# A change to a kernel

A Trainium2 kernel in raw Bass. Each change is traced through the code before it is run; then its result is given, and at the end why.

## The inputs

From the reference program:

~~~python
kernel_name = 'mk_adaln_d1_jaxref_r8_b8add2'
~~~

The reference program's inputs, by name, type and shape:

~~~text
L0_attn_x: float32 [8, 512, 128]
L0_attn_W_in: float32 [256, 128]
L0_attn_conv_w: float32 [128, 3]
L0_attn_W_x: float32 [96, 128]
L0_attn_W_dt: float32 [128, 64]
L0_attn_b_dt: float32 [128]
L0_attn_A_log: float32 [128, 16]
L0_attn_D_param: float32 [128]
L0_attn_W_C: float32 [128, 16]
L0_attn_W_out: float32 [128, 128]
L0_ffn_gate_w: float32 [2, 128]
L0_ffn_w1: float32 [2, 128, 512]
L0_ffn_b1: float32 [2, 512]
L0_ffn_w2: float32 [2, 512, 128]
L0_ffn_b2: float32 [2, 128]
L0_ffn_sw1: float32 [128, 512]
L0_ffn_sb1: float32 [512]
L0_ffn_sw2: float32 [512, 128]
L0_ffn_sb2: float32 [128]
L0_c: float32 [8, 128]
L0_wmod: float32 [128, 768]
~~~

## The kernel

This version passes the check below. Parts that the changes do not touch are left out, as marked.

~~~python
from contextlib import ExitStack
import numpy as np
import concourse.bass as bass
from concourse import mybir
FP32 = mybir.dt.float32
FP32R = mybir.dt.float32r
BF16 = mybir.dt.bfloat16
ALU = mybir.AluOpType
ACT = mybir.ActivationFunctionType
AX = mybir.AxisListType.X
BATCH, T, D = 8, 512, 128
STATES, RANK, HIDDEN, EXPERTS = 16, 64, 512, 2
NETS = EXPERTS + 1
CHUNKS = T // 128
HCH = HIDDEN // 128
TILES = NETS * HCH
PER_UNIT = 2
UNITS = STATES // PER_UNIT
ADDS = UNITS - 1
HALF = 32
LN_EPS, DT_EPS, GATE_FLOOR = 1e-5, 1e-5, 0.25
RING = 4
G_RING = 3
COLS = {}
# ... lines 25 to 29 left out
N_COLS = _at
SLOT_TILES = [[2], [3, 4], [5], [6, 7], [8], [9, 10], [11], [0, 1]]
MASK_AFTER = SLOT_TILES[0][-1]
assert MASK_AFTER < HCH - 1 and sorted(sum(SLOT_TILES, [])) == list(range(TILES))
MISC_ORDER = [("c", -1), ("o", -1), ("dt", 1), ("x2t", -1), ("b", 1), ("xn2t", -1), ("gate", -1)]
def adaln_kernel(nc, x, xT, cols, wsq, wmod, wlow, w1, w2, sel, ident, outT):
    ctx = ExitStack()
    with ctx:
        def sb(name, shape, dt=FP32):
            return ctx.enter_context(nc.sbuf_tensor(name, shape, dt))
        def sem(name):
            return ctx.enter_context(nc.semaphore(name))
        cols_sb = sb("cols_sb", [128, N_COLS])
        wsq_sb = sb("wsq_sb", [128, 4 * D])
        wmod_sb = sb("wmod_sb", [128, 6 * D])
        wlow_sb = sb("wlow_sb", [RANK, 4 * D])
        w1_sb = sb("w1_sb", [128, NETS, HIDDEN])
        w2_sb = sb("w2_sb", [128, NETS, HCH, D])
        sel_in = sb("sel_in", [128, STATES])
        ident_sb = sb("ident_sb", [128, 128])
        ident_bf = sb("ident_bf", [128, 128], BF16)
        sel_sb = sb("sel_sb", [128, STATES, 128], FP32R)
        m_dt = sb("m_dt", [128, D])
        m_c = sb("m_c", [128, D])
        a_pos = sb("a_pos", [128, STATES])
        a_neg = sb("a_neg", [128, STATES])
        b2_sum = sb("b2_sum", [128, 1])
        b2_gb = sb("b2_gb", [128, BATCH])
        c_silu = sb("c_silu", [128, BATCH])
        mod = sb("mod", [128, 6, BATCH])
        g_sign = sb("g_sign", [128, 2, BATCH])
        g_size = sb("g_size", [128, 2, BATCH])
        ones_col = sb("ones_col", [128, 1])
        half_neg = sb("half_neg", [128, BATCH * CHUNKS])
        eps_row = sb("eps_row", [128, CHUNKS])
        def col(name, i=0, n=1):
            return cols_sb[:, COLS[name][0] + i:COLS[name][0] + i + n]
        w_xc, w_z = wsq_sb[:, 0:D], wsq_sb[:, D:2 * D]
# ... lines 68 to 85 left out
        x2_norm, x2_tok = x_norm[:, 0], x_tok[:, 0]
# ... lines 87 to 90 left out
        dt_abs = sb("dt_abs", [128, T])
        dt_log = sb("dt_log", [128, T])
        dt_pos = sb("dt_pos", [128, T])
        x2_two = sb("x2_two", [128, 2, CHUNKS, 128])
        b_stats = sb("b_stats", [128, CHUNKS, 6])
        b_mv = sb("b_mv", [128, CHUNKS, 2])
        b_var = sb("b_var", [128, CHUNKS])
        b_rstd = sb("b_rstd", [128, CHUNKS])
        mean_two = sb("mean_two", [128, CHUNKS])
        neg_mean = sb("neg_mean", [128, CHUNKS])
        b_shift = sb("b_shift", [128, CHUNKS])
        h2 = sb("h2", [128, NETS, T])
        g_max = sb("g_max", [128, CHUNKS])
        g_sub = sb("g_sub", [128, CHUNKS, EXPERTS])
        g_exp = sb("g_exp", [128, CHUNKS, EXPERTS])
        g_den = sb("g_den", [128, CHUNKS])
        g_inv = sb("g_inv", [128, CHUNKS])
        g_prob = sb("g_prob", [128, CHUNKS, EXPERTS])
        g_first = sb("g_first", [128, CHUNKS], BF16)
        g_ring = sb("g_ring", [128, G_RING, T])
        net_sb = sb("net_sb", [128, T])
        out_sb = sb("out_sb", [128, T])
        bank = ctx.enter_context(nc.psum_tensor("bank", [128, 8, 512], FP32))
        misc = bank[:, 7, :]
        net_out = bank[:, 6, :]
        ld_cols, ld_wsq, ld_wmod, ld_wlow = sem("ld_cols"), sem("ld_wsq"), sem("ld_wmod"), sem("ld_wlow")
        ld_w1, ld_w2, ld_sel, ld_ident, ld_xT = sem("ld_w1"), sem("ld_w2"), sem("ld_sel"), sem("ld_ident"), sem("ld_xT")
        ld_x = [sem("ld_x_0"), sem("ld_x_1"), sem("ld_x_2_3"), sem("ld_x_4_5"), sem("ld_x_6_7")]
# ... lines 119 to 126 left out
        zs_done, xs_done = sem("zs_done"), sem("xs_done")
        b_mm, b_hi, b_lo, dt_mm = sem("b_mm"), sem("b_hi"), sem("b_lo"), sem("dt_mm")
        dt_act, dt_relu, dt_done, u_done = sem("dt_act"), sem("dt_relu"), sem("dt_done"), sem("u_done")
        b_cast, decay_done, bu_done, scan_done = sem("b_cast"), sem("decay_done"), sem("bu_done"), sem("scan_done")
        units_added, sum_done = sem("units_added"), sem("sum_done")
        c_mm, cs_done, y_done, o_mm, attn_done, x2_done = (sem("c_mm"), sem("cs_done"), sem("y_done"), sem("o_mm"),
                                                           sem("attn_done"), sem("x2_done"))
        x2t_mm, b_stats_done, b_mv_done = sem("x2t_mm"), sem("b_stats_done"), sem("b_mv_done")
        x2_tok_done = sem("x2_tok_done")
        b_var_done, b_rstd_done, b_norm_done = sem("b_var_done"), sem("b_rstd_done"), sem("b_norm_done")
        xn2t_mm, h2_done = sem("xn2t_mm"), sem("h2_done")
        gate_mm, gate_dve, gate_exp = sem("gate_mm"), sem("gate_dve"), sem("gate_exp")
        mask_mm, first_done, second_done = sem("mask_mm"), sem("first_done"), sem("second_done")
        net_scaled = sem("net_scaled")
        hid_mm, hid_done, net_mm = sem("hid_mm"), sem("hid_done"), sem("net_mm")
        out_done, stored = sem("out_done"), sem("stored")
        MISC_FREED = {"b": (b_lo, 1, 1), "gate": (gate_dve, 6, 2), "c": (cs_done, 1, 1), "o": (attn_done, 1, 1),
                      "dt": (dt_act, 3, 1), "x2t": (x2_tok_done, 1, 1),
                      "xn2t": (h2_done, 1, 1)}
        def seq(tile, b):
            return tile[:, bass.ds(b * T, T)]
        def settled(eng):
            eng.wait_ge(consts_set, 4)
        def hidden_bank(parity, t):
            return bank[:, 4 + (parity + t + (t > MASK_AFTER)) % 2]
        def mask_bank(parity):
            return bank[:, 4 + (parity + MASK_AFTER + 1) % 2]
        def units_released(i, k):
            k -= RING
            if k < 0:
                i, k = i - 1, k + UNITS
            return ADDS * i + max(k, 1)
        def stages(i):
            if not isinstance(i, int):
                return dict.fromkeys(("prepare", "scan", "mix", "experts"), True)
            return {n: 0 <= i + o < BATCH for n, o in
                    (("prepare", 1), ("scan", 0), ("mix", -1), ("experts", -2))}
        FIRST_LOOPED, END_LOOPED = 3, BATCH - 1
        GROUPS = [(0, 1), (1, 2), (2, 4), (4, 6), (6, 8)]
        assert GROUPS[-1][1] == BATCH
        def run_steps(eng, step):
            for i in range(FIRST_LOOPED):
                step(i, i % 2)
            with eng.Fori(0, (END_LOOPED - FIRST_LOOPED) // 2) as q:
                for half in range(2):
                    step(FIRST_LOOPED + half + 2 * q, (FIRST_LOOPED + half) % 2)
            for i in range(END_LOOPED, BATCH + 2):
                step(i, i % 2)
        block = ctx.enter_context(nc.Block())
        @block.sync
        def _(sp):
            x_v = x.rearrange("b (c p) d -> p b c d", p=128)
            for (first, end), loaded in zip(GROUPS, ld_x):
                sp.dma_start(x_tok[:, first:end], x_v[:, first:end]).then_inc(loaded, 16)
                if first == 0:
                    sp.dma_start(ident_sb[:], ident).then_inc(ld_ident, 16)
                    sp.dma_start(wsq_sb[:], wsq).then_inc(ld_wsq, 16)
            sp.dma_start(wlow_sb[:], wlow).then_inc(ld_wlow, 16)
            sp.dma_start(x_res[:], xT).then_inc(ld_xT, 16)
            sp.dma_start(w1_sb[:], w1).then_inc(ld_w1, 16)
            sp.dma_start(w2_sb[:], w2).then_inc(ld_w2, 16)
            with sp.Fori(0, BATCH) as b:
                sp.wait_ge(out_done, b + 1)
                sp.dma_start(outT[:, bass.ds(b * T, T)], out_sb[:]).then_inc(stored, 16)
            sp.wait_ge(stored, 16 * BATCH)
        @block.tensor
        def _(pe):
            pe.wait_ge(ld_wmod, 16)
            pe.wait_ge(cond_done, 1)
            for m in range(6):
                last = nc.tensor.matmul(bank[:, 2, m * BATCH:(m + 1) * BATCH], wmod_sb[:, m * D:(m + 1) * D], c_silu[:],
                                        start=True, stop=True)
            last.then_inc(mod_mm, 1)
            def transposes(b, par, normalised, count):
                pe.wait_ge(normalised, count)
                if not isinstance(b, int) or b >= 2:
                    pe.wait_ge(a_h_done, b - 1)
                for c in range(CHUNKS):
                    last = nc.tensor.transpose(bank[:, 4 + par, c * 128:(c + 1) * 128], x_norm[:, par, c], ident_sb[:])
                last.then_inc(a_xt_done, 1)
            def project(b, par):
                pe.wait_ge(a_h_done, b + 1)
                if not isinstance(b, int) or b >= 2:
                    pe.wait_ge(conv_done, 2 * b - 2)
                nc.tensor.matmul(bank[:, 6 + par], w_xc, h1[:, par], start=True, stop=True).then_inc(xc_mm, 1)
                if not isinstance(b, int) or b >= 2:
                    pe.wait_ge(zs_done, b - 1)
                nc.tensor.matmul(bank[:, par], w_z, h1[:, par], start=True, stop=True).then_inc(z_mm, 1)
            pe.wait_ge(ld_ident, 16)
            transposes(0, 0, a_norm_done, CHUNKS)
            pe.wait_ge(ld_wlow, 16)
            nc.tensor.matmul(bank[:, 3, 0:D], wlow_sb[:, 0:D], wlow_sb[:, D:2 * D], start=True, stop=True)
            nc.tensor.matmul(bank[:, 3, D:2 * D], wlow_sb[:, 2 * D:3 * D], wlow_sb[:, 3 * D:4 * D],
                             start=True, stop=True).then_inc(low_mm, 1)
            pe.wait_ge(ld_wsq, 16)
            transposes(1, 1, a_norm_done, 2 * CHUNKS)
            project(0, 0)
            def pair(q):
                b = 2 * q + 1
                transposes(b + 1, 0, a_norm_done, CHUNKS * (q + 3))
                project(b, 1)
                transposes(b + 2, 1, a_norm_pool, 2 * (q + 1))
                project(b + 1, 0)
            with pe.Fori(0, BATCH // 2 - 2) as q:
                pair(q)
            pe.wait_ge(mod_done, 1)
            pe.wait_ge(low_done, 2)
            pe.wait_ge(xs_done, 1)
            nc.tensor.matmul(bank[:, 2], w_b, seq(xs_all, 0), start=True, stop=True).then_inc(b_mm, 1)
            nc.tensor.matmul(bank[:, 3], m_dt[:], seq(xs_all, 0), start=True, stop=True).then_inc(dt_mm, 1)
            pair(BATCH // 2 - 2)
            project(BATCH - 1, 1)
            pe.wait_ge(zs_done, BATCH)
            pe.wait_ge(dt_relu, 1)
            pe.wait_ge(dt_act, 1)
            pe.wait_ge(sel_done, 1)
            pe.wait_ge(ident_done, 1)
            pe.wait_ge(ld_w1, 16)
            pe.wait_ge(ld_w2, 16)
            def misc_free(user, i):
                names = [n for n, _ in MISC_ORDER]
                at = names.index(user)
                if isinstance(i, int):
                    for n, (name, o) in enumerate(MISC_ORDER):
                        done = min(max(i + o + (n < at), 0), BATCH)
                        if done and name != user:
                            s, per, read = MISC_FREED[name]
                            pe.wait_ge(s, per * (done - 1) + read)
                else:
                    name, o = MISC_ORDER[at - 1]
                    s, per, read = MISC_FREED[name]
                    pe.wait_ge(s, per * (i + o - (at == 0)) + read)
            def step(i, par):
                on = stages(i)
                p, j, f = i + 1, i - 1, i - 2
                def hidden(b, parity, t):
                    if t == 0:
                        pe.wait_ge(h2_done, b + 1)
                    if t == min(HCH, MASK_AFTER + 2):
                        pe.wait_ge(first_done, b + 1)
                    if t == 2 * HCH:
                        pe.wait_ge(second_done, b + 1)
                    n = TILES * b + t - (t != MASK_AFTER + 1)
                    if not isinstance(b, int) or n > 0:
                        pe.wait_ge(hid_done, n)
                    e, m = divmod(t, HCH)
                    nc.tensor.matmul(hidden_bank(parity, t), w1_sb[:, e, m * 128:(m + 1) * 128], h2[:, e],
                                     start=True, stop=True).then_inc(hid_mm, 1)
                def output(b, t):
                    e, m = divmod(t, HCH)
                    if t == 0 and (not isinstance(b, int) or b > 0):
                        pe.wait_ge(net_scaled, b)
                    pe.wait_ge(hid_done, TILES * b + t + 1)
                    nc.tensor.matmul(net_out, w2_sb[:, e, m], g_ring[:, t % G_RING],
                                     start=(t == 0), stop=(t == TILES - 1)).then_inc(net_mm, 1)
                def experts_tiles(b, parity, k):
                    for t in SLOT_TILES[k]:
                        hidden(b, parity, t)
                        if t:
                            output(b, t - 1)
                    if t == TILES - 1:
                        output(b, t)
                for k in range(UNITS):
                    if on["scan"]:
# ... lines 291 to 295 left out
                        for s in range(PER_UNIT):
                            last = nc.tensor.matmul(bank[:, PER_UNIT * (k % 2) + s], sel_sb[:, PER_UNIT * k + s],
                                                    b_two[:, par], start=True, stop=True)
                        last.then_inc(b_cast, 1)
                    if k == 1 and on["mix"]:
                        misc_free("c", i)
                        nc.tensor.matmul(misc, m_c[:], seq(xs_all, j), start=True, stop=True).then_inc(c_mm, 1)
                    if k == 2 and on["mix"]:
                        misc_free("o", i)
                        pe.wait_ge(y_done, j + 1)
                        nc.tensor.matmul(misc, w_out, y_sb, start=True, stop=True).then_inc(o_mm, 1)
                    if k == 3 and on["prepare"]:
                        if isinstance(i, int) and i == 0:
                            pe.wait_ge(conv_done, 2 * BATCH)
                            pe.wait_ge(xs_done, BATCH)
                        misc_free("dt", i)
                        nc.tensor.matmul(misc, m_dt[:], seq(xs_all, p), start=True, stop=True).then_inc(dt_mm, 1)
                    if k == 4 and on["mix"]:
                        misc_free("x2t", i)
                        pe.wait_ge(x2_done, j + 1)
                        for c in range(CHUNKS):
                            last = nc.tensor.transpose(misc[:, c * 128:(c + 1) * 128], x2_two[:, 1 - par, c], ident_sb[:])
                        last.then_inc(x2t_mm, 1)
                    if k == 5 and on["prepare"]:
                        misc_free("b", i)
                        nc.tensor.matmul(misc, w_b, seq(xs_all, p), start=True, stop=True).then_inc(b_mm, 1)
                    if k == 7 and on["mix"]:
                        misc_free("gate", i)
                        for c in range(CHUNKS):
                            last = nc.tensor.matmul(misc[:, EXPERTS * c:EXPERTS * (c + 1)], h2[:, 0, c * 128:(c + 1) * 128],
                                                    col("gate", 0, EXPERTS), start=True, stop=True)
                        last.then_inc(gate_mm, 1)
                    if k < UNITS - 1 and on["experts"]:
                        experts_tiles(f, par, k)
                    if k == 6 and on["mix"]:
                        misc_free("xn2t", i)
                        pe.wait_ge(b_norm_done, CHUNKS * j + CHUNKS)
                        for c in range(CHUNKS):
                            last = nc.tensor.transpose(misc[:, c * 128:(c + 1) * 128], x2_norm[:, c], ident_sb[:])
                        last.then_inc(xn2t_mm, 1)
                    if k == 0 and on["experts"]:
                        pe.wait_ge(hid_done, TILES * f + MASK_AFTER)
                        pe.wait_ge(gate_dve, 6 * f + 6)
                        mask = mask_bank(par)
                        for c in range(CHUNKS):
                            last = nc.tensor.matmul(mask[:, c * 128:(c + 1) * 128],
                                                    g_first[:, c:c + 1].to_broadcast([128, 128]), ident_bf[:],
                                                    start=True, stop=True)
                        last.then_inc(mask_mm, 1)
                    if k == UNITS - 1 and on["mix"]:
                        experts_tiles(j, 1 - par, k)
            run_steps(pe, step)
        @block.scalar
        def _(act):
            act.dma_start(cols_sb[:], cols).then_inc(ld_cols, 16)
            act.dma_start(wmod_sb[:], wmod).then_inc(ld_wmod, 16)
            act.dma_start(sel_in[:], sel).then_inc(ld_sel, 16)
            act.wait_ge(ld_cols, 16)
            nc.scalar.activation(c_silu[:], col("c", 0, BATCH), ACT.Silu).then_inc(cond_done, 1)
            act.wait_ge(ld_sel, 16)
            nc.scalar.activation(sel_sb[:], sel_in[:].unsqueeze(2).to_broadcast([128, STATES, 128]), ACT.Copy).then_inc(sel_done, 1)
            def modulate(b, par):
                act.wait_ge(a_xt_done, b + 1)
                if not isinstance(b, int) or b >= 2:
                    act.wait_ge(z_mm, b - 1)
                settled(act)
                nc.scalar.activation(h1[:, par], bank[:, 4 + par], ACT.Identity, bias=mod[:, 0, bass.ds(b, 1)],
                                     scale=mod[:, 1, bass.ds(b, 1)]).then_inc(a_h_done, 1)
            def middle_tap_and_z(b, par):
                act.wait_ge(xc_mm, b + 1)
                if not isinstance(b, int) or b >= 2:
                    act.wait_ge(xs_done, b - 1)
                nc.scalar.activation(conv[:, par], bank[:, 6 + par], ACT.Copy, scale=col("conv", 1)).then_inc(conv_mid, 1)
                act.wait_ge(z_mm, b + 1)
                settled(act)
                nc.scalar.activation(seq(zs_all, b), bank[:, par], ACT.Silu).then_inc(zs_done, 1)
            def silu_conv(b, par):
                act.wait_ge(conv_done, 2 * b + 2)
                settled(act)
                nc.scalar.activation(seq(xs_all, b), conv[:, par], ACT.Silu).then_inc(xs_done, 1)
            def split_b(p, par, projected):
                act.wait_ge(b_mm, p + 1)
                nc.scalar.activation(b_two[:, par], projected, ACT.Copy).then_inc(b_hi, 1)
            def dt_parts(p, projected):
                act.wait_ge(dt_mm, p + 1)
                if not isinstance(p, int) or p > 0:
                    act.wait_ge(dt_done, p)
                nc.scalar.activation(dt_pos[:], projected, ACT.Relu, bias=col("b_dt")).then_inc(dt_relu, 1)
                nc.scalar.activation(dt_abs[:], projected, ACT.Abs, bias=col("b_dt")).then_inc(dt_act, 1)
            def dt_logarithm(p):
                act.wait_ge(dt_act, 3 * p + 1)
                nc.scalar.activation(dt_abs[:], dt_abs[:], ACT.Exp, scale=-1.0).then_inc(dt_act, 1)
                act.wait_ge(dt_act, 3 * p + 2)
                nc.scalar.activation(dt_log[:], dt_abs[:], ACT.Ln, bias=ones_col[:]).then_inc(dt_act, 1)
            def decays(i, k, par):
                if k == 0:
                    act.wait_ge(dt_done, i + 1)
                n = UNITS * i + k - RING + 1
                if not isinstance(i, int) or n > 0:
                    act.wait_ge(scan_done, n)
                for s in range(PER_UNIT):
                    n = PER_UNIT * k + s
                    last = nc.scalar.activation(a_ring[:, k % RING, s, 1:T], dt_two[:, par, 1:T], ACT.Exp,
                                                scale=a_neg[:, n:n + 1])
                last.then_inc(decay_done, 1)
            act.wait_ge(mod_done, 1)
            modulate(0, 0)
            modulate(1, 1)
            middle_tap_and_z(0, 0)
            def pair(q):
                b = 2 * q + 1
                modulate(b + 1, 0)
                middle_tap_and_z(b, 1)
                silu_conv(b - 1, 0)
                modulate(b + 2, 1)
                middle_tap_and_z(b + 1, 0)
                silu_conv(b, 1)
            with act.Fori(0, BATCH // 2 - 2) as q:
                pair(q)
            split_b(0, 0, bank[:, 2])
            pair(BATCH // 2 - 2)
            middle_tap_and_z(BATCH - 1, 1)
            silu_conv(BATCH - 2, 0)
            dt_parts(0, bank[:, 3])
            silu_conv(BATCH - 1, 1)
            nc.scalar.preload_act_table_set("natural_log_exp_and_others")
            dt_logarithm(0)
            nc.scalar.activation(a_pos[:], col("a_log", 0, STATES), ACT.Exp).then_inc(a_exp_done, 1)
            act.wait_ge(a_exp_done, 1)
            nc.scalar.activation(a_neg[:], a_pos[:], ACT.Copy, scale=-1.0).then_inc(a_done, 1)
            act.wait_ge(a_done, 1)
            act.wait_ge(consts_set, 4)
            decays(0, 0, 0)
            def step(i, par):
                on = stages(i)
                p, j, f = i + 1, i - 1, i - 2
                for k in range(UNITS):
                    if k == 7 and on["experts"]:
                        act.wait_ge(net_mm, TILES * f + TILES)
                        if not isinstance(f, int) or f > 0:
                            act.wait_ge(out_done, f)
                        settled(act)
                        nc.scalar.activation(net_sb[:], net_out, ACT.Identity, bias=b2_gb[:, bass.ds(f, 1)],
                                             scale=mod[:, 5, bass.ds(f, 1)]).then_inc(net_scaled, 1)
                    if k == 3 and on["prepare"]:
                        dt_parts(p, misc)
                    if k == 4 and on["mix"]:
                        act.wait_ge(x2t_mm, j + 1)
                        if not isinstance(j, int) or j > 0:
                            act.wait_ge(b_norm_done, CHUNKS * j)
                        nc.scalar.activation(x2_tok.rearrange("p c d -> p (c d)"), misc, ACT.Copy).then_inc(x2_tok_done, 1)
                    if k == 5 and on["prepare"]:
                        split_b(p, 1 - par, misc)
                    if k == 7 and on["mix"]:
                        act.wait_ge(gate_dve, 6 * j + 2)
                        nc.scalar.activation(g_exp[:], g_sub[:], ACT.Exp).then_inc(gate_exp, 1)
                    if on["experts" if k < UNITS - 1 else "mix"]:
                        b, parity = (f, par) if k < UNITS - 1 else (j, 1 - par)
                        for t in SLOT_TILES[k]:
                            act.wait_ge(hid_mm, TILES * b + t + 1)
                            n = TILES * b + t - G_RING + 1
                            if not isinstance(b, int) or n > 0:
                                act.wait_ge(net_mm, n)
                            nc.scalar.activation(g_ring[:, t % G_RING], hidden_bank(parity, t), ACT.Relu,
                                                 bias=col("b1", t)).then_inc(hid_done, 1)
                    if k == 5 and on["mix"]:
                        act.wait_ge(b_rstd_done, 2 * j + 2)
                        for c in range(CHUNKS):
                            nc.scalar.activation(x2_norm[:, c], x2_tok[:, c], ACT.Identity, bias=b_shift[:, c:c + 1],
                                                 scale=b_rstd[:, c:c + 1]).then_inc(b_norm_done, 1)
                    if k == 6 and on["mix"]:
                        act.wait_ge(xn2t_mm, j + 1)
                        if not isinstance(j, int) or j > 0:
                            act.wait_ge(second_done, j)
                            act.wait_ge(hid_mm, TILES * j - TILES + HCH)
                        settled(act)
                        nc.scalar.activation(h2[:, 0], misc, ACT.Identity, bias=mod[:, 3, bass.ds(j, 1)],
                                             scale=mod[:, 4, bass.ds(j, 1)]).then_inc(h2_done, 1)
                    if k == 4 and on["prepare"]:
                        dt_logarithm(p)
                    if k < UNITS - 1 and on["scan"]:
                        decays(i, k + 1, par)
                    if k == UNITS - 1 and on["prepare"]:
                        decays(p, 0, 1 - par)
            run_steps(act, step)
        @block.vector
        def _(dve):
            nc.vector.memset(ones_col[:], 1.0).then_inc(consts_set, 1)
            nc.vector.memset(half_neg[:], -0.5).then_inc(consts_set, 1)
            nc.vector.memset(a_ring[:, :, :, 0:1], 0.0).then_inc(consts_set, 1)
            nc.vector.memset(eps_row[:], LN_EPS).then_inc(consts_set, 1)
            def statistics(n):
                first, end = GROUPS[n]
                dve.wait_ge(ld_x[n], 16)
                for b in range(first, end):
                    for c in range(CHUNKS):
                        last = nc.vector.bn_stats(a_stats[:, CHUNKS * b + c], x_tok[:, b, c])
                last.then_inc(a_stats_done, 1)
                g = slice(CHUNKS * first, CHUNKS * end)
                even, odd = a_stats[:, g, 0:3], a_stats[:, g, 3:6]
# ... lines 496 to 506 left out
            def normalise(b, par):
                if not isinstance(b, int) or b >= 2:
                    dve.wait_ge(a_xt_done, b - 1)
                for c in range(CHUNKS):
                    stat = bass.ds(b * CHUNKS + c, 1)
                    nc.vector.tensor_scalar(x_norm[:, par, c], x_tok[:, bass.ds(b, 1), c], a_mean[:, stat],
                                            a_rstd[:, stat], ALU.subtract, ALU.mult).then_inc(a_norm_done, 1)
            def convolve(b, par):
                xc = bank[:, 6 + par]
                dve.wait_ge(conv_mid, b + 1)
                nc.vector.scalar_tensor_tensor(conv[:, par, 1:T], xc[:, 0:T - 1], col("conv", 0), conv[:, par, 1:T],
                                               ALU.mult, ALU.add).then_inc(conv_done, 1)
                dve.wait_ge(conv_done, 2 * b + 1)
                nc.vector.scalar_tensor_tensor(conv[:, par, 0:T - 1], xc[:, 1:T], col("conv", 2), conv[:, par, 0:T - 1],
                                               ALU.mult, ALU.add).then_inc(conv_done, 1)
            def b_low(p, par, projected):
                dve.wait_ge(b_hi, p + 1)
                low = b_two[HALF:2 * HALF, par]
                nc.vector.tensor_tensor(low, projected[HALF:2 * HALF], low, ALU.subtract).then_inc(b_lo, 1)
            def dt_sum(p, par):
                dve.wait_ge(dt_relu, p + 1)
                dve.wait_ge(dt_act, 3 * p + 3)
                nc.vector.scalar_tensor_tensor(dt_two[:, par], dt_log[:], DT_EPS, dt_pos[:],
                                               ALU.add, ALU.add).then_inc(dt_done, 1)
# ... lines 531 to 535 left out
            mps = bank[:, 2, 0:6 * BATCH].rearrange("p (m b) -> p m b", b=BATCH)
            nc.vector.tensor_copy(mod[:], mps).then_inc(mod_step, 1)
            nc.vector.tensor_tensor(b2_sum[:], col("b2", 0), col("b2", 1), ALU.add).then_inc(mod_step, 1)
            dve.wait_ge(mod_step, 2)
            gates, scales = mod[:, 2:6:3], mod[:, 1:5:3]
            nc.vector.tensor_scalar(scales, scales, 1.0, None, ALU.add).then_inc(mod_step, 1)
            nc.vector.tensor_scalar(g_sign[:], gates, 0.0, 2.0, ALU.is_ge, ALU.mult).then_inc(mod_step, 1)
            nc.vector.tensor_scalar(g_size[:], gates, -1.0, GATE_FLOOR, ALU.mult, ALU.max).then_inc(mod_step, 1)
            nc.vector.tensor_tensor(b2_sum[:], b2_sum[:], col("b2", 2), ALU.add).then_inc(mod_step, 1)
            dve.wait_ge(mod_step, 6)
            nc.vector.tensor_tensor(g_size[:], gates, g_size[:], ALU.max).then_inc(mod_step, 1)
            dve.wait_ge(mod_step, 7)
            nc.vector.scalar_tensor_tensor(gates, g_sign[:], -1.0, g_size[:], ALU.add, ALU.mult).then_inc(mod_step, 1)
            dve.wait_ge(mod_step, 8)
            nc.vector.tensor_scalar(b2_gb[:], mod[:, 5], b2_sum[:], None, ALU.mult).then_inc(mod_done, 1)
            dve.wait_ge(a_rstd_done, 2)
            normalise(1, 1)
# ... lines 553 to 556 left out
            dve.wait_ge(ld_ident, 16)
            nc.vector.tensor_copy(ident_bf[:], ident_sb[:]).then_inc(ident_done, 1)
            for b in range(0, BATCH, 2):
                group = b // 2 + 2
# ... lines 561 to 571 left out
            def step(i, par):
                on = stages(i)
                p, j, f = i + 1, i - 1, i - 2
                for k in range(UNITS):
                    pair = bank[:, PER_UNIT * (k % 2):PER_UNIT * (k % 2) + PER_UNIT]
                    if on["scan"]:
                        if k == 0:
                            dve.wait_ge(u_done, i + 1)
                        dve.wait_ge(b_cast, UNITS * i + k + 1)
                        u_rep = u_two[:, par].unsqueeze(1).to_broadcast([128, PER_UNIT, T])
                        nc.vector.tensor_tensor(pair, pair, u_rep, ALU.mult).then_inc(bu_done, 1)
                    if k == 1 and on["mix"]:
                        dve.wait_ge(c_mm, j + 1)
                        dve.wait_ge(sum_done, j + 1)
                        nc.vector.tensor_tensor(y_sb, misc, s_sum[:], ALU.mult).then_inc(cs_done, 1)
                        dve.wait_ge(cs_done, j + 1)
                        nc.vector.scalar_tensor_tensor(y_sb, seq(xs_all, j), col("d"), y_sb,
# ... lines 589 to 595 left out
                    if k == 4 and on["mix"]:
                        dve.wait_ge(x2_tok_done, j + 1)
                        for c in range(CHUNKS):
                            nc.vector.bn_stats(b_stats[:, c], x2_tok[:, c]).then_inc(b_stats_done, 1)
                        dve.wait_ge(b_stats_done, CHUNKS * j + CHUNKS)
                        nc.vector.tensor_tensor(mean_two[:], b_stats[:, :, 1], b_stats[:, :, 4], ALU.add).then_inc(b_mv_done, 1)
# ... lines 602 to 605 left out
                    if k == 7 and on["mix"]:
                        scores = misc[:, 0:EXPERTS * CHUNKS].rearrange("p (c e) -> p c e", e=EXPERTS)
                        dve.wait_ge(gate_mm, j + 1)
                        nc.vector.tensor_reduce(g_max[:], scores, AX, ALU.max).then_inc(gate_dve, 1)
                        dve.wait_ge(gate_dve, 6 * j + 1)
                        nc.vector.tensor_tensor(g_sub[:], scores, g_max[:].unsqueeze(2).to_broadcast([128, CHUNKS, EXPERTS]),
                                                ALU.subtract).then_inc(gate_dve, 1)
                    if on["scan"]:
                        dve.wait_ge(bu_done, UNITS * i + k + 1)
                        dve.wait_ge(decay_done, UNITS * i + k + 1)
                        n = units_released(i, k)
                        if not isinstance(i, int) or UNITS * i + k >= RING:
# ... lines 618 to 638 left out
        def _(pool):
            pool.wait_ge(consts_set, 4)
            def rstd(n):
                first, end = GROUPS[n]
                g = slice(CHUNKS * first, CHUNKS * end)
                pool.wait_ge(a_sum_done, 3 * n + 3)
                nc.gpsimd.tensor_tensor(a_rstd[:, g], a_var[:, g], half_neg[:, g], ALU.pow).then_inc(a_rstd_done, 1)
            def normalise(n):
                b = 2 * n + 3
                tokens = bass.ds(CHUNKS * b, CHUNKS)
                pool.wait_ge(a_xt_done, 2 * n + 2)
                nc.gpsimd.tensor_tensor(x_norm[:, 1], x_tok[:].rearrange("p b c d -> p (b c) d")[:, tokens],
                                        a_mean[:, tokens].unsqueeze(2).to_broadcast([128, CHUNKS, D]),
                                        ALU.subtract).then_inc(a_norm_pool, 1)
                pool.wait_ge(a_norm_pool, 2 * n + 1)
                nc.gpsimd.tensor_tensor(x_norm[:, 1], x_norm[:, 1],
                                        a_rstd[:, tokens].unsqueeze(2).to_broadcast([128, CHUNKS, D]),
                                        ALU.mult).then_inc(a_norm_pool, 1)
            rstd(0)
            rstd(1)
            for group in range(2, len(GROUPS)):
                rstd(group)
                pool.wait_ge(a_rstd_done, group + 1)
                normalise(group - 2)
            def make_u(p, par):
                pool.wait_ge(dt_done, p + 1)
                nc.gpsimd.tensor_tensor(u_two[:, par], dt_two[:, par], seq(xs_all, p), ALU.mult).then_inc(u_done, 1)
            pool.wait_ge(ld_xT, 16)
            def step(i, par):
                on = stages(i)
                p, j, f = i + 1, i - 1, i - 2
                for k in range(UNITS):
                    if k == 4 and on["mix"]:
                        pool.wait_ge(b_mv_done, (CHUNKS + 1) * (j + 1))
                        if not isinstance(j, int) or j > 0:
                            pool.wait_ge(b_norm_done, CHUNKS * j)
                        nc.gpsimd.tensor_tensor(b_var[:], b_mv[:, :, 1], eps_row[:], ALU.add)
                        nc.gpsimd.tensor_tensor(neg_mean[:], mean_two[:], half_neg[:, 0:CHUNKS], ALU.mult).then_inc(b_var_done, 1)
                        pool.wait_ge(b_var_done, j + 1)
                        nc.gpsimd.tensor_tensor(b_rstd[:], b_var[:], half_neg[:, 0:CHUNKS], ALU.pow).then_inc(b_rstd_done, 1)
                        pool.wait_ge(b_rstd_done, 2 * j + 1)
                        nc.gpsimd.tensor_tensor(b_shift[:], neg_mean[:], b_rstd[:], ALU.mult).then_inc(b_rstd_done, 1)
                    if k == 2 and on["mix"]:
                        pool.wait_ge(attn_done, j + 1)
                        if not isinstance(j, int) or j > 1:
                            pool.wait_ge(out_done, j - 1)
                        nc.gpsimd.tensor_tensor(x2_two[:, 1 - par].rearrange("p c t -> p (c t)"), attn, seq(x_res, j),
                                                ALU.add).then_inc(x2_done, 1)
                    if on["scan"] and k:
                        pool.wait_ge(scan_done, UNITS * i + k + 1)
                        n = ADDS * i + k - 1
                        if not isinstance(i, int) or n > 0:
                            pool.wait_ge(units_added, n)
                        if k == 1 and (not isinstance(i, int) or i > 0):
                            pool.wait_ge(sum_done, i)
                        into = s_ring[:, 0] if k == 1 else s_acc[:]
                        nc.gpsimd.tensor_tensor(s_acc[:], into, s_ring[:, k % RING], ALU.add).then_inc(units_added, 1)
                    if k == 0 and on["experts"]:
                        pool.wait_ge(first_done, f + 1)
                        nc.gpsimd.tensor_tensor(h2[:, 2], h2[:, 0], h2[:, 1], ALU.subtract).then_inc(second_done, 1)
                    if k == 5 and on["prepare"]:
                        make_u(p, 1 - par)
                if on["scan"]:
                    pool.wait_ge(units_added, ADDS * i + ADDS)
                    if not isinstance(i, int) or i > 0:
                        pool.wait_ge(cs_done, i)
                    nc.gpsimd.tensor_tensor(s_sum[:], s_acc[:, 0], s_acc[:, 1], ALU.add).then_inc(sum_done, 1)
                if on["experts"]:
                    pool.wait_ge(net_scaled, f + 1)
                    if not isinstance(f, int) or f > 0:
                        pool.wait_ge(stored, 16 * f)
                    nc.gpsimd.tensor_tensor(out_sb[:], net_sb[:], x2_two[:, par].rearrange("p c t -> p (c t)"),
                                            ALU.add).then_inc(out_done, 1)
            run_steps(pool, step)
def kernel(**inputs):
# ... lines 714 to 716 left out
    def put(a):
        return np.ascontiguousarray(a)
# ... lines 719 to 749 left out
    aps = [nc.dram_tensor(k, v.shape, mybir.dt.from_np(v.dtype), kind="ExternalInput").ap() for k, v in arrays.items()]
    outT = nc.dram_tensor("outT", (D, BATCH * T), FP32, kind="ExternalOutput").ap()
# ... lines 752 to 755 left out
~~~

## The check

Each version is built for the chip and then run in the instruction-level simulator with its race detector on. The run must end, and the outputs must be finite and agree with the reference within bounds. A version can fail by a data race, a semaphore race, a deadlock, NaN or inf, wrong values, a read of memory that it has not written, or a refusal by the build. The simulator fills memory that was never written with NaN and refuses most reads of bytes that still belong to an earlier tile.

## Change 1, to the kernel above

~~~diff
--- before.py
+++ after.py
@@ -45,6 +45,8 @@
         wlow_sb = sb("wlow_sb", [RANK, 4 * D])
         w1_sb = sb("w1_sb", [128, NETS, HIDDEN])
         w2_sb = sb("w2_sb", [128, NETS, HCH, D])
+        w1_high = sb("w1_high", [128, HIDDEN], FP32R)
+        w1_low = sb("w1_low", [128, HIDDEN], FP32R)
         sel_in = sb("sel_in", [128, STATES])
         ident_sb = sb("ident_sb", [128, 128])
         ident_bf = sb("ident_bf", [128, 128], BF16)
@@ -100,6 +102,8 @@
         neg_mean = sb("neg_mean", [128, CHUNKS])
         b_shift = sb("b_shift", [128, CHUNKS])
         h2 = sb("h2", [128, NETS, T])
+        h2_high = sb("h2_high", [128, T], FP32R)
+        h2_low = sb("h2_low", [128, T], FP32R)
         g_max = sb("g_max", [128, CHUNKS])
         g_sub = sb("g_sub", [128, CHUNKS, EXPERTS])
         g_exp = sb("g_exp", [128, CHUNKS, EXPERTS])
@@ -137,12 +141,13 @@
         xn2t_mm, h2_done = sem("xn2t_mm"), sem("h2_done")
         gate_mm, gate_dve, gate_exp = sem("gate_mm"), sem("gate_dve"), sem("gate_exp")
         mask_mm, first_done, second_done = sem("mask_mm"), sem("first_done"), sem("second_done")
-        net_scaled = sem("net_scaled")
+        net_scaled, h2_low_done = sem("net_scaled"), sem("h2_low_done")
+        w1_high_done, w1_low_done = sem("w1_high_done"), sem("w1_low_done")
         hid_mm, hid_done, net_mm = sem("hid_mm"), sem("hid_done"), sem("net_mm")
         out_done, stored = sem("out_done"), sem("stored")
         MISC_FREED = {"b": (b_lo, 1, 1), "gate": (gate_dve, 6, 2), "c": (cs_done, 1, 1), "o": (attn_done, 1, 1),
                       "dt": (dt_act, 3, 1), "x2t": (x2_tok_done, 1, 1),
-                      "xn2t": (h2_done, 1, 1)}
+                      "xn2t": (h2_done, 2, 2)}
         def seq(tile, b):
             return tile[:, bass.ds(b * T, T)]
         def settled(eng):
@@ -241,6 +246,7 @@
             pe.wait_ge(dt_act, 1)
             pe.wait_ge(sel_done, 1)
             pe.wait_ge(ident_done, 1)
+            pe.wait_ge(w1_low_done, 1)
             pe.wait_ge(ld_w1, 16)
             pe.wait_ge(ld_w2, 16)
             def misc_free(user, i):
@@ -261,7 +267,7 @@
                 p, j, f = i + 1, i - 1, i - 2
                 def hidden(b, parity, t):
                     if t == 0:
-                        pe.wait_ge(h2_done, b + 1)
+                        pe.wait_ge(h2_low_done, b + 1)
                     if t == min(HCH, MASK_AFTER + 2):
                         pe.wait_ge(first_done, b + 1)
                     if t == 2 * HCH:
@@ -270,8 +276,14 @@
                     if not isinstance(b, int) or n > 0:
                         pe.wait_ge(hid_done, n)
                     e, m = divmod(t, HCH)
-                    nc.tensor.matmul(hidden_bank(parity, t), w1_sb[:, e, m * 128:(m + 1) * 128], h2[:, e],
-                                     start=True, stop=True).then_inc(hid_mm, 1)
+                    rows = slice(m * 128, (m + 1) * 128)
+                    out = hidden_bank(parity, t)
+                    if e == 0:
+                        nc.tensor.matmul(out, w1_high[:, rows], h2_high[:], start=True, stop=False)
+                        nc.tensor.matmul(out, w1_low[:, rows], h2_high[:], start=False, stop=False)
+                        nc.tensor.matmul(out, w1_high[:, rows], h2_low[:], start=False, stop=True).then_inc(hid_mm, 1)
+                    else:
+                        nc.tensor.matmul(out, w1_sb[:, e, rows], h2[:, e], start=True, stop=True).then_inc(hid_mm, 1)
                 def output(b, t):
                     e, m = divmod(t, HCH)
                     if t == 0 and (not isinstance(b, int) or b > 0):
@@ -319,20 +331,14 @@
                     if k == 5 and on["prepare"]:
                         misc_free("b", i)
                         nc.tensor.matmul(misc, w_b, seq(xs_all, p), start=True, stop=True).then_inc(b_mm, 1)
-                    if k == 7 and on["mix"]:
-                        misc_free("gate", i)
-                        for c in range(CHUNKS):
-                            last = nc.tensor.matmul(misc[:, EXPERTS * c:EXPERTS * (c + 1)], h2[:, 0, c * 128:(c + 1) * 128],
-                                                    col("gate", 0, EXPERTS), start=True, stop=True)
-                        last.then_inc(gate_mm, 1)
-                    if k < UNITS - 1 and on["experts"]:
-                        experts_tiles(f, par, k)
                     if k == 6 and on["mix"]:
                         misc_free("xn2t", i)
                         pe.wait_ge(b_norm_done, CHUNKS * j + CHUNKS)
                         for c in range(CHUNKS):
                             last = nc.tensor.transpose(misc[:, c * 128:(c + 1) * 128], x2_norm[:, c], ident_sb[:])
                         last.then_inc(xn2t_mm, 1)
+                    if k < UNITS - 1 and on["experts"]:
+                        experts_tiles(f, par, k)
                     if k == 0 and on["experts"]:
                         pe.wait_ge(hid_done, TILES * f + MASK_AFTER)
                         pe.wait_ge(gate_dve, 6 * f + 6)
@@ -344,6 +350,13 @@
                         last.then_inc(mask_mm, 1)
                     if k == UNITS - 1 and on["mix"]:
                         experts_tiles(j, 1 - par, k)
+                    if k == 7 and on["mix"]:
+                        misc_free("gate", i)
+                        pe.wait_ge(h2_done, 2 * j + 2)
+                        for c in range(CHUNKS):
+                            last = nc.tensor.matmul(misc[:, EXPERTS * c:EXPERTS * (c + 1)], h2[:, 0, c * 128:(c + 1) * 128],
+                                                    col("gate", 0, EXPERTS), start=True, stop=True)
+                        last.then_inc(gate_mm, 1)
             run_steps(pe, step)
         @block.scalar
         def _(act):
@@ -418,6 +431,8 @@
             silu_conv(BATCH - 2, 0)
             dt_parts(0, bank[:, 3])
             silu_conv(BATCH - 1, 1)
+            act.wait_ge(ld_w1, 16)
+            nc.scalar.activation(w1_high[:], w1_sb[:, 0], ACT.Copy).then_inc(w1_high_done, 1)
             nc.scalar.preload_act_table_set("natural_log_exp_and_others")
             dt_logarithm(0)
             nc.scalar.activation(a_pos[:], col("a_log", 0, STATES), ACT.Exp).then_inc(a_exp_done, 1)
@@ -446,6 +461,16 @@
                         nc.scalar.activation(x2_tok.rearrange("p c d -> p (c d)"), misc, ACT.Copy).then_inc(x2_tok_done, 1)
                     if k == 5 and on["prepare"]:
                         split_b(p, 1 - par, misc)
+                    if k == 6 and on["mix"]:
+                        act.wait_ge(xn2t_mm, j + 1)
+                        if not isinstance(j, int) or j > 0:
+                            act.wait_ge(h2_low_done, j)
+                            act.wait_ge(second_done, j)
+                            act.wait_ge(hid_mm, TILES * j - TILES + HCH)
+                        settled(act)
+                        for h in (h2_high[:], h2[:, 0]):
+                            nc.scalar.activation(h, misc, ACT.Identity, bias=mod[:, 3, bass.ds(j, 1)],
+                                                 scale=mod[:, 4, bass.ds(j, 1)]).then_inc(h2_done, 1)
                     if k == 7 and on["mix"]:
                         act.wait_ge(gate_dve, 6 * j + 2)
                         nc.scalar.activation(g_exp[:], g_sub[:], ACT.Exp).then_inc(gate_exp, 1)
@@ -463,14 +488,6 @@
                         for c in range(CHUNKS):
                             nc.scalar.activation(x2_norm[:, c], x2_tok[:, c], ACT.Identity, bias=b_shift[:, c:c + 1],
                                                  scale=b_rstd[:, c:c + 1]).then_inc(b_norm_done, 1)
-                    if k == 6 and on["mix"]:
-                        act.wait_ge(xn2t_mm, j + 1)
-                        if not isinstance(j, int) or j > 0:
-                            act.wait_ge(second_done, j)
-                            act.wait_ge(hid_mm, TILES * j - TILES + HCH)
-                        settled(act)
-                        nc.scalar.activation(h2[:, 0], misc, ACT.Identity, bias=mod[:, 3, bass.ds(j, 1)],
-                                             scale=mod[:, 4, bass.ds(j, 1)]).then_inc(h2_done, 1)
                     if k == 4 and on["prepare"]:
                         dt_logarithm(p)
                     if k < UNITS - 1 and on["scan"]:
@@ -664,6 +681,8 @@
                 pool.wait_ge(dt_done, p + 1)
                 nc.gpsimd.tensor_tensor(u_two[:, par], dt_two[:, par], seq(xs_all, p), ALU.mult).then_inc(u_done, 1)
             pool.wait_ge(ld_xT, 16)
+            pool.wait_ge(w1_high_done, 1)
+            nc.gpsimd.tensor_tensor(w1_low[:], w1_sb[:, 0], w1_high[:], ALU.subtract).then_inc(w1_low_done, 1)
             def step(i, par):
                 on = stages(i)
                 p, j, f = i + 1, i - 1, i - 2
@@ -684,6 +703,11 @@
                             pool.wait_ge(out_done, j - 1)
                         nc.gpsimd.tensor_tensor(x2_two[:, 1 - par].rearrange("p c t -> p (c t)"), attn, seq(x_res, j),
                                                 ALU.add).then_inc(x2_done, 1)
+                    if k == 6 and on["mix"]:
+                        pool.wait_ge(h2_done, 2 * j + 2)
+                        if not isinstance(j, int) or j > 0:
+                            pool.wait_ge(hid_mm, TILES * j - TILES + HCH)
+                        nc.gpsimd.tensor_tensor(h2_low[:], h2[:, 0], h2_high[:], ALU.subtract).then_inc(h2_low_done, 1)
                     if on["scan"] and k:
                         pool.wait_ge(scan_done, UNITS * i + k + 1)
                         n = ADDS * i + k - 1
~~~

### Trace

1. The hunks, in order.
 - SBUF: adds `w1_high`, `w1_low` [128, 512] FP32R.
 - SBUF: adds `h2_high`, `h2_low` [128, 512] FP32R.
 - Semaphores: adds `h2_low_done`, `w1_high_done`, `w1_low_done`; `MISC_FREED["xn2t"]` becomes `(h2_done, 2, 2)`.
 - PE start: `pe.wait_ge(w1_low_done, 1)`.
 - PE `hidden`: tile 0 waits on `h2_low_done` instead of `h2_done`; tiles with e == 0 become three accumulating matmuls in bank 4 or 5.
 - PE step: the k == 7 gate block leaves its place before `experts_tiles`; the k == 6 transposes into `misc` (bank 7) now precede `experts_tiles(f, par, 6)`.
 - PE step: the gate block returns after `experts_tiles(j, 1 - par, k)`, with a `h2_done` wait.
 - ACT start: writes `w1_high` after `ld_w1`.
 - ACT step: the k == 6 block that writes `h2[:, 0]` moves ahead of the ReLU tiles, writes `h2_high` too, and gains a `h2_low_done` wait; the old block is removed.
 - Pool start: writes `w1_low`.
 - Pool step: at k == 6 writes `h2_low`.

2. First writes of the new weights. ACT waits `ld_w1` at 16, copies `w1_sb[:, 0]` to `w1_high` and increments `w1_high_done`. Pool waits `w1_high_done` at 1, subtracts into `w1_low` and increments `w1_low_done`. PE waits on that before any step. Load, copy, subtract and matmul form a chain. All operands are in SBUF, so Pool touches no PSUM. Does this startup chain block? Nothing printed in ACT up to that copy needs a Pool result later than the normalisations, and Pool has finished those before its wait. It runs through.

3. Space. Four tiles of 512 four-byte elements add 8 KiB per partition. The full total rests on declarations that are left out, so no sum is formed.

4. Accumulation in `hidden`. The first matmul has `start=True`, the next two `start=False`, all to the same full bank on one queue. The Trainium skill page "PSUM — Partial Sum Buffer" states that the first matmul clears the written bits of its bank and quadrants and that later ones add. No other group enters between the three. ACT reads only after `hid_mm`, which the third matmul increments; the skill's TensorE page has MATMULs complete in program order. The group is whole when read.

5. Reuse of `h2_high`. Its readers for token block j-1 are the e == 0 matmuls and Pool's subtraction. Before writing block j, ACT waits `h2_low_done` at j and `hid_mm` at `TILES * j - TILES + HCH`; for j = 1 these are 1 and 4, so tiles 0 to 3 of block 0 are done. `h2_low` is overwritten by Pool after the same `hid_mm` count. Both are covered.

6. Reuse of `h2[:, 0]`. The printed `h2[:, 2]` subtraction is covered by ACT's `second_done` wait at j. The gate matmul of j-1 precedes `gate_dve`, whose sixth count PE awaits before the mask transfer. The DVE line that writes `h2[:, 1]` and increments `first_done` is left out, so its operands are not traced here.

7. `h2_done` counts. It now rises by two per block. Pool waits 2j+2, the gate waits 2j+2, and the `misc_free("gate", i)` count for xn2t is 2(i-1)+2 = 2j+2. For i = 1 each gives 2. The old b+1 wait in `hidden` is gone, replaced by `h2_low_done` at b+1, which implies both ACT writes. The counts agree.

8. The k == 6 reorder. PE now issues transposes, then tile 11 of f. ACT now waits `xn2t_mm`, writes both copies, then handles the ReLU of tile 11. Can PE's transposes wait on a ReLU still behind them? They wait on `b_norm_done` (ACT, k == 5) and on `b_lo` for block i+1, which DVE's `b_low` raises after ACT's k == 5 `split_b`. Tile 11 needs `hid_done` at 12f+10, supplied at ACT k == 5. Both queues pass k == 6. Pool's `h2_low` waits on `h2_done`, which that ACT block supplies.

9. The k == 7 reorder, at the first trip with "mix" on: i = 1, j = 0, and "experts" off because f = -1. PE order is now `experts_tiles(j, 1 - par, k)` with `SLOT_TILES[7] = [0, 1]`, then the gate matmuls.
 - `hidden(0, ., 0)`: `h2_low_done` at 1, no `hid_done` wait since n = -1. It issues and `hid_mm` reaches 1.
 - `hidden(0, ., 1)`: n = 0, no wait. `hid_mm` reaches 2.
 - `if t: output(b, t - 1)` calls `output(0, 0)`: `pe.wait_ge(hid_done, TILES * b + t + 1)` is `hid_done` >= 1.
 - Only after that do the gate matmuls come, with `last.then_inc(gate_mm, 1)`.

10. Who raises `hid_done` to 1? The printed increment is the ACT ReLU loop. At k == 7 ACT's order is: the "experts" block (off), then `act.wait_ge(gate_dve, 6 * j + 2)` = 2 and `g_exp`, and only then the tile loop with `then_inc(hid_done, 1)`. The diff moved the k == 6 block ahead but left this gate wait ahead of the loop. So ACT sits at `gate_dve` >= 2 before its first ReLU.

11. Who raises `gate_dve` to 2? DVE at k == 7 executes `dve.wait_ge(gate_mm, j + 1)` = 1, then the `tensor_reduce` and `tensor_tensor` that give counts 1 and 2. `gate_mm` is incremented only by the last gate matmul on PE.

12. The ring. PE waits for `hid_done` 1 ahead of the gate. ACT waits for `gate_dve` 2 ahead of the ReLU. DVE waits for `gate_mm` 1. Could a hidden line break it? Some DVE lines are left out, but the six gate counts per block begin with the printed reduction, and ACT's loop already supplies all twelve `hid_done` counts per block. The printed lines give no other source. Before the change the gate matmul preceded `experts_tiles` at k == 7, so DVE could answer first; that order is what went away.

13. Does anything fail earlier? In step i = 0 "mix" and "experts" are off, so only the startup additions run, and step 2 closes those. Slots 0 to 6 of i = 1 add the transposes, the two activations and the Pool subtraction, covered in steps 5, 7 and 8. The operand types are the remaining small doubt: FP32R outputs from ACT already exist as `sel_sb`, while Pool writing FP32R is new. The Trainium skill does not forbid it.

14. Weighing. The waiting ring at i = 1, k = 7 holds on every schedule, since each engine's stream meets its own wait before the instruction that would release the others. A build objection to the FP32R output from Pool is only a possibility. The forecast is that the run stops with PE, ACT and DVE waiting on one another at the first gate.

Verdict before the run: it deadlocks (chance of passing: 3 in 100).

### Result

The version deadlocked.

~~~text
DeadlockException: Deadlock detected!
simulate(): machine quiescent with 14 timeline(s) still parked — deadlock:
  Core 0: ACT waits for DVE, DVE waits for PE, PE waits for ACT.
  The program has branches, so an instruction said to be still to come may never run.
  Core 0: ACT is stuck at I-1424 (Activation, kernel.py:476): gate_dve (Sem168) is 0 and must be >= 2. DVE I-2373 (TensorReduce, kernel.py:626) would add 1, but DVE is stuck at it; 35 more instructions would add to it.
  Core 0: DVE is stuck at I-2373 (TensorReduce, kernel.py:626): gate_mm (Sem167) is 0 and must be >= 1. PE I-309 (Matmult, kernel.py:357) would add 1, but comes 7 instructions after I-298, where PE is stuck; 5 more instructions would add to it.
  Core 0: PE is stuck at I-298 (Matmult, kernel.py:292): hid_done (Sem178) is 0 and must be >= 1. ACT I-1426 (Activation, kernel.py:484) would ad
~~~

## Trying a fix

Steps 10 to 12 found this ring: ACT I-1424 wants gate_dve 2, DVE I-2373 gate_mm 1, PE I-298 hid_done 1. ACT's gate exponential must follow its k == 7 ReLU tiles; moving ACT keeps the diff's new PE order.

~~~diff
--- before.py
+++ after.py
@@ -472,7 +472,4 @@
                             nc.scalar.activation(h, misc, ACT.Identity, bias=mod[:, 3, bass.ds(j, 1)],
                                                  scale=mod[:, 4, bass.ds(j, 1)]).then_inc(h2_done, 1)
-                    if k == 7 and on["mix"]:
-                        act.wait_ge(gate_dve, 6 * j + 2)
-                        nc.scalar.activation(g_exp[:], g_sub[:], ACT.Exp).then_inc(gate_exp, 1)
                     if on["experts" if k < UNITS - 1 else "mix"]:
                         b, parity = (f, par) if k < UNITS - 1 else (j, 1 - par)
@@ -484,4 +481,7 @@
                             nc.scalar.activation(g_ring[:, t % G_RING], hidden_bank(parity, t), ACT.Relu,
                                                  bias=col("b1", t)).then_inc(hid_done, 1)
+                    if k == 7 and on["mix"]:
+                        act.wait_ge(gate_dve, 6 * j + 2)
+                        nc.scalar.activation(g_exp[:], g_sub[:], ACT.Exp).then_inc(gate_exp, 1)
                     if k == 5 and on["mix"]:
                         act.wait_ge(b_rstd_done, 2 * j + 2)
~~~

ACT's ReLUs of tiles 0 and 1 need only hidden matmuls and older outputs, so PE gets its hid_done counts and reaches the gate. DVE then raises gate_dve to 2 and ACT follows. No count changes, and decays(p, 0) stays behind the exponential. The remaining risk is a second fault that the deadlock hid, in the left-out DVE lines or in the split's values; it weighs less than the closed ring. Chance of passing: 85 in 100.

The patched version passed the check.

The pass confirms that the ring is gone and that no second fault shows in the simulator; the patched version was not run on a chip. It cures the fault and keeps the whole diff, but the gate exponential no longer precedes the k == 7 ReLUs. "must follow its k == 7 ReLU tiles" is too strong: following tile 0's ReLU is enough, and PE's gate block before `experts_tiles` is another place.

## Why change 1 failed

The rule comes from the code and from each queue's program order: no wait in a ring can be met when each increment stands behind a wait of that ring in its own engine's program. ACT had this order before the change too; PE's gate matmuls, ahead of `experts_tiles`, protected it.

A chip would hang too: the Trainium skill's page on hangs names unsatisfiable semaphore waits as a cause, and its PSUM page gives ACT and DVE strict FIFO queues.

The trace in hindsight. The forecast was right. Steps 9 to 12 decided it, and they hold.

Recounts agree: `hid_mm` 4 at j = 1, `h2_done` 2j+2, tile 11's `hid_done` 12f+10. The message's further increments fit as well: 6 emitted "mix" bodies give 36 for `gate_dve` (1 + 35) and 6 for `gate_mm` (1 + 5).

Step 13's open doubt about Pool writing FP32R is settled for the build, since the program reached the simulator, and for the check, since the patched version ran to its end with values within bounds. Its claim that this is "new" is a guess, because some buffers are declared in left-out lines. Step 6 left the DVE write of `h2[:, 1]` untraced because its line is left out; the patched version's pass shows no fault there.

To carry over. When a block that signals another engine is moved later on its own queue, list every wait it now stands behind, and follow each to its producer to see whether that producer first waits, directly or through a third engine, for the moved signal.
